# A change to a kernel

A Trainium2 kernel in Tile for eight cores. Each change is traced through the code before it is run; then its result is given, and at the end why.

## The reference

~~~python
import numpy as np
import jax
import jax.numpy as jnp
def _softmax(x, axis=-1):
    return jax.nn.softmax(x, axis=axis)
def _gelu(x):
    return jax.nn.gelu(x, approximate=True)
def _silu(x):
    return jax.nn.silu(x)
def _sigmoid(x):
    return jax.nn.sigmoid(x)
def _layernorm(x, axis=-1, eps=1e-05):
    m = jnp.mean(x, axis=axis, keepdims=True)
    v = jnp.var(x, axis=axis, keepdims=True)
    return (x - m) / jnp.sqrt(v + eps)
def _scatter_add(tgt, idx, src, axis=0):
    return tgt.at[idx].add(src)
def _segment_sum(src, seg, n):
    return jax.ops.segment_sum(src, seg, n)
kernel_name = 'mk_seq_postln_d1_jaxref_r4_957358'
def setup_float32(seed: int=0):
    np.random.seed(seed)
    _w = jnp.asarray
    def _L0_attn_setup():
        import jax, jax.numpy as jnp
        import numpy as np
        N_HEAD = 16
        def _rope_cos_sin(T, D):
            half = D // 2
            i = jnp.arange(half, dtype=jnp.float32)
            alpha = 1.0 / 10000.0 ** (2.0 * i / D)
            ang = jnp.arange(T, dtype=jnp.float32)[:, None] * alpha
            return (jnp.cos(ang), jnp.sin(ang))
        def _apply_rope(t, cos, sin):
            half = t.shape[-1] // 2
            xr, xi = (t[..., :half], t[..., half:])
            return jnp.concatenate([xr * cos - xi * sin, xr * sin + xi * cos], axis=-1)
        key = jax.random.key(0)
        ks = jax.random.split(key, 5)
        B, T, C = (4, 512, 256)
        s = 0.02
        x = jax.random.normal(ks[0], (B, T, C), jnp.float32)
        wq = jax.random.normal(ks[1], (C, C), jnp.float32) * s
        wk = jax.random.normal(ks[2], (C, C), jnp.float32) * s
        wv = jax.random.normal(ks[3], (C, C), jnp.float32) * s
        wp = jax.random.normal(ks[4], (C, C), jnp.float32) * s
        zb = jnp.zeros((C,), jnp.float32)
        return {'x': x, 'wq': wq, 'bq': zb, 'wk': wk, 'bk': zb, 'wv': wv, 'bv': zb, 'wp': wp, 'bp': zb}
    _L0_attn_in = _L0_attn_setup()
    def _L0_ffn_setup():
        import jax, jax.numpy as jnp
        import numpy as np
        TOP_K = 8
        NUM_EXPERTS = 32
        HIDDEN = 256
        EXPERT_DIM = 128
        key = jax.random.key(0)
        k1, k2, k3, k4 = jax.random.split(key, 4)
        hidden_states = jax.random.normal(k1, (1, 512, HIDDEN), dtype=jnp.float32)
        gate_w = jax.random.normal(k2, (NUM_EXPERTS, HIDDEN), dtype=jnp.float32) * 0.02
        gate_up_w = jax.random.normal(k3, (NUM_EXPERTS, 2 * EXPERT_DIM, HIDDEN), dtype=jnp.float32) * 0.02
        down_w = jax.random.normal(k4, (NUM_EXPERTS, HIDDEN, EXPERT_DIM), dtype=jnp.float32) * 0.02
        return {'hidden_states': hidden_states, 'gate_w': gate_w, 'gate_up_w': gate_up_w, 'down_w': down_w}
    _L0_ffn_in = _L0_ffn_setup()
    _d = {'L0_attn_x': _L0_attn_in['x'], 'L0_attn_wq': _L0_attn_in['wq'], 'L0_attn_bq': _L0_attn_in['bq'], 'L0_attn_wk': _L0_attn_in['wk'], 'L0_attn_bk': _L0_attn_in['bk'], 'L0_attn_wv': _L0_attn_in['wv'], 'L0_attn_bv': _L0_attn_in['bv'], 'L0_attn_wp': _L0_attn_in['wp'], 'L0_attn_bp': _L0_attn_in['bp'], 'L0_ffn_gate_w': _L0_ffn_in['gate_w'], 'L0_ffn_gate_up_w': _L0_ffn_in['gate_up_w'], 'L0_ffn_down_w': _L0_ffn_in['down_w']}
    _x0 = _d['L0_attn_x']
    _d['L0_attn_x'] = jax.random.normal(jax.random.fold_in(jax.random.key(0), 1), (16, 512, 256), dtype=_x0.dtype)
    del _x0
    return _d
def reference_float32(L0_attn_x, L0_attn_wq, L0_attn_bq, L0_attn_wk, L0_attn_bk, L0_attn_wv, L0_attn_bv, L0_attn_wp, L0_attn_bp, L0_ffn_gate_w, L0_ffn_gate_up_w, L0_ffn_down_w):
    def _L0_attn_ref(x, wq, bq, wk, bk, wv, bv, wp, bp):
        import jax, jax.numpy as jnp
        import numpy as np
        N_HEAD = 16
        def _rope_cos_sin(T, D):
            half = D // 2
            i = jnp.arange(half, dtype=jnp.float32)
            alpha = 1.0 / 10000.0 ** (2.0 * i / D)
            ang = jnp.arange(T, dtype=jnp.float32)[:, None] * alpha
            return (jnp.cos(ang), jnp.sin(ang))
        def _apply_rope(t, cos, sin):
            half = t.shape[-1] // 2
            xr, xi = (t[..., :half], t[..., half:])
            return jnp.concatenate([xr * cos - xi * sin, xr * sin + xi * cos], axis=-1)
        B, T, C = x.shape
        H = N_HEAD
        D = C // H
        def heads(w, b):
            return (x @ w.T + b).reshape(B, T, H, D).transpose(0, 2, 1, 3)
        q, k, v = (heads(wq, bq), heads(wk, bk), heads(wv, bv))
        cos, sin = _rope_cos_sin(T, D)
        q = _apply_rope(q, cos, sin)
        k = _apply_rope(k, cos, sin)
        scale = 1.0 / np.sqrt(D).astype(np.float32)
        att = jnp.einsum('bhtd,bhsd->bhts', q, k) * scale
        causal = jnp.tril(jnp.ones((T, T), bool))
        att = jnp.where(causal, att, jnp.float32(-jnp.inf))
        att = jax.nn.softmax(att, axis=-1)
        y = jnp.einsum('bhts,bhsd->bhtd', att, v)
        y = y.transpose(0, 2, 1, 3).reshape(B, T, C)
        return y @ wp.T + bp
    def _L0_ffn_ref(hidden_states, gate_w, gate_up_w, down_w):
        import jax, jax.numpy as jnp
        import numpy as np
        TOP_K = 8
        NUM_EXPERTS = 32
        HIDDEN = 256
        EXPERT_DIM = 128
        B, S, H = hidden_states.shape
        x = hidden_states.reshape(-1, H)
        logits = x @ gate_w.T
        probs = jax.nn.softmax(logits.astype(jnp.float32), axis=-1)
        top_w, top_idx = jax.lax.top_k(probs, TOP_K)
        top_w = top_w / jnp.sum(top_w, axis=-1, keepdims=True)
        top_w = top_w.astype(x.dtype)
        comb = jnp.sum(jax.nn.one_hot(top_idx, NUM_EXPERTS, dtype=x.dtype) * top_w[..., None], axis=1)
        def body(acc, ws):
            guw, dw, w_e = ws
            gu = x @ guw.T
            g, u = jnp.split(gu, 2, axis=-1)
            y = u * jax.nn.silu(g) @ dw.T
            return (acc + y * w_e[:, None], None)
        init = jnp.zeros_like(x)
        out, _ = jax.lax.scan(body, init, (gate_up_w, down_w, comb.T))
        return out.reshape(B, S, H)
    x = L0_attn_x
    x = _layernorm(x + _L0_attn_ref(x, L0_attn_wq, L0_attn_bq, L0_attn_wk, L0_attn_bk, L0_attn_wv, L0_attn_bv, L0_attn_wp, L0_attn_bp), axis=-1)
    x = _layernorm(x + _L0_ffn_ref(x, L0_ffn_gate_w, L0_ffn_gate_up_w, L0_ffn_down_w), axis=-1)
    return x
_drawn_inputs = setup_float32
def setup_float32(seed=0):
    import zlib
    import numpy as np
    out = dict(_drawn_inputs(seed))
    spreads = {'L0_attn_bq': (0.0, 0.8),
     'L0_attn_bk': (0.0, 0.8),
     'L0_attn_bv': (0.0, 0.1),
     'L0_attn_bp': (0.0, 0.1)}
    factors = {'L0_attn_wq': 8.0,
     'L0_attn_wk': 8.0,
     'L0_attn_wv': 4.666,
     'L0_ffn_gate_w': 8.0,
     'L0_ffn_gate_up_w': 8.0,
     'L0_ffn_down_w': 8.0}
    for name, (base, spread) in spreads.items():
        noise = np.random.default_rng([zlib.crc32(name.encode()), seed]).standard_normal(out[name].shape)
        drawn = base * np.exp(spread * noise) if base else spread * noise
        out[name] = jnp.asarray(drawn.astype(out[name].dtype))
    for name, factor in factors.items():
        out[name] = (out[name] * factor).astype(out[name].dtype)
    return out
def setup_inputs():
    return {k: jnp.asarray(v).astype(jnp.bfloat16) for k, v in setup_float32(0).items()}
def reference(**inputs):
    out = reference_float32(**{k: v.astype(jnp.float32) for k, v in inputs.items()})
    return jax.tree.map(lambda v: v.astype(jnp.bfloat16), out)
~~~

## The kernel

This version passes the check below.

~~~python
import numpy as np
import ml_dtypes
import concourse.bass as bass
from concourse import mybir
from concourse.kernels.custom_comms.mesh import tile_mesh_allgather_device
F32 = mybir.dt.float32
BF = mybir.dt.bfloat16
ACTF = mybir.ActivationFunctionType
ALU = mybir.AluOpType
AX = mybir.AxisListType
EPS = 1e-5
KAPPA = 0.02 * 16.0
C0 = 13.0
CAP = 64
NC = CAP // 16
Y_BUFS = 2
FR = 63.0 / 128.0
MAGIC = 12582912.0
F16 = mybir.dt.float16
U16 = mybir.dt.uint16
def input_shard_spec():
    return {"L0_attn_x": (("core_a", "core_b", "hbm"), None, None)}
def _tables():
    half = np.arange(8, dtype=np.float64)
    alpha = 1.0 / 10000.0 ** (2.0 * half / 16)
    ang = np.arange(512, dtype=np.float64)[None, :] * alpha[:, None]
    c, s = np.cos(ang), np.sin(ang)
    blk = np.concatenate([c, c, -s, s], 0)
    trig = np.tile(blk, (4, 1)).astype(np.float32)
    expand = np.zeros((128, 256), np.float32)
    for o in range(128):
        h, d = divmod(o, 16)
        base = (h // 4) * 128 + 32 * (h % 4)
        expand[o, base + d] = 1
        expand[o, base + 16 + (d + 8) % 16] = 1
    dq = np.zeros((128, 128), np.float32)
    dk = np.zeros((128, 128), np.float32)
    aq = np.zeros((128, 128), np.float32)
    for i in range(4):
        for d in range(16):
            for r in (d, 16 + d):
                dq[32 * i + r, 32 * i + d] = 0.25
                dk[32 * i + r, 32 * i + d] = 1
        aq[32 * i:32 * i + 32, 32 * i + 16] = -KAPPA / 16.0
    ident = np.eye(128, dtype=np.float32)
    tri = (np.arange(128)[:, None] <= np.arange(128)[None, :]).astype(np.float32)
    tristrict = (np.arange(128)[:, None] < np.arange(128)[None, :]).astype(np.float32)
    ones = np.ones((128, 128), np.float32)
    cb = np.concatenate([ident, tri, expand, dq, dk, aq, tristrict, ones], 1).astype(ml_dtypes.bfloat16)
    krow = np.zeros((128, 1), np.float32)
    krow[16::32] = 1
    p = np.arange(128)
    eoff = np.tile(np.tile(np.arange(32) * CAP + 1, 2)[None, :], (128, 1))
    mask16 = (p[:, None] // 16 == np.arange(8)[None, :])
    rsel = (p[:, None] % 16 == p[None, :] % 16)
    cf = np.concatenate([trig, krow, np.full((128, 4), -0.5), eoff, mask16, rsel], 1).astype(np.float32)
    ia = np.broadcast_to(np.arange(16)[None, :, None], (128, 16, 64)).reshape(128, -1)
    ib = np.broadcast_to(np.arange(NC)[None, :, None] - 64, (128, NC, 64)).reshape(128, -1)
    tk = np.broadcast_to(p[:, None, None] + 128 * np.arange(2)[None, :, None], (128, 2, 32)).reshape(128, -1)
    ch = np.concatenate([ia, ib, tk, rsel], 1).astype(np.float16)
    return cb, cf, ch
def kernel(tc, ins, outs):
    nc = tc.nc
    x, out = ins["L0_attn_x"], outs[0]
    cb_np, cf_np, ch_np = _tables()
    cb_d = nc.inline_tensor(cb_np, name="cb")
    cf_d = nc.inline_tensor(cf_np, name="cf")
    ch_d = nc.inline_tensor(ch_np, name="ch")
    from contextlib import ExitStack
    with ExitStack() as st:
        cp = st.enter_context(tc.tile_pool(name="cp", bufs=1))
        wk_ = st.enter_context(tc.tile_pool(name="wk", bufs=2))
        pp = st.enter_context(tc.tile_pool(name="pp", bufs=2))
        ps_s = st.enter_context(tc.tile_pool(name="ps_s", bufs=3, space=bass.MemoryType.PSUM))
        ps_m = st.enter_context(tc.tile_pool(name="ps_m", bufs=3, space=bass.MemoryType.PSUM))
        ps_y = st.enter_context(tc.tile_pool(name="ps_y", bufs=1, space=bass.MemoryType.PSUM))
        ps_a = st.enter_context(tc.tile_pool(name="ps_a", bufs=1, space=bass.MemoryType.PSUM))
        xT = []
        for b in range(2):
            xT.append(cp.tile([128, 2, 512], BF, name="xT%d" % b))
            if b == 0:
                nc.sync.dma_start_transpose(xT[b][:], x[b])
        cb = cp.tile([128, cb_np.shape[1]], BF, name="cbt")
        nc.scalar.dma_start(cb[:], cb_d[:, :])
        wn = {}
        for n in ("wq", "wk"):
            wn[n] = cp.tile([128, 2, 256], BF, name=n + "n")
            nc.scalar.dma_start(wn[n][:], ins["L0_attn_" + n][:, :].rearrange("(m p) c -> p m c", p=128))
        bcol = cp.tile([128, 3, 2], BF, name="bcol")
        for i, n in enumerate(("bq", "bk", "bv")):
            nc.gpsimd.dma_start(bcol[:, i, :], ins["L0_attn_" + n][:].rearrange("(m p) -> p m", p=128))
        cf = cp.tile([128, cf_np.shape[1]], F32, name="cft")
        nc.scalar.dma_start(cf[:], cf_d[:, :])
        wT = {}
        for n in ("wv", "wp"):
            wT[n] = cp.tile([128, 2, 256], BF, name=n + "T")
            nc.sync.dma_start_transpose(wT[n][:], ins["L0_attn_" + n][:, :])
        nc.sync.dma_start_transpose(xT[1][:], x[1])
        gT = cp.tile([128, 2, 32], BF, name="gT")
        nc.sync.dma_start_transpose(gT[:], ins["L0_ffn_gate_w"][:, :])
        res = cp.tile([128, 8, 256], BF, name="res")
        X = res
        for b in range(2):
            nc.scalar.dma_start(X[:, 4 * b:4 * b + 4, :], x[b].rearrange("(t p) c -> p t c", p=128))
        bpr = cp.tile([128, 256], BF, name="bpr")
        nc.gpsimd.dma_start(bpr[:], ins["L0_attn_bp"][:].unsqueeze(0).to_broadcast([128, 256]))
        ch = cp.tile([128, ch_np.shape[1]], F16, name="cht")
        nc.scalar.dma_start(ch[:], ch_d[:, :])
        guT = cp.tile([128, 2, 8192], BF, name="guT")
        dT = cp.tile([128, 1, 8192], BF, name="dT")
        for i in range(4):
            nc.sync.dma_start_transpose(guT[:, :, i * 2048:(i + 1) * 2048], ins["L0_ffn_gate_up_w"][8 * i:8 * i + 8].rearrange("e r c -> (e r) c"))
            nc.sync.dma_start_transpose(dT[:, :, i * 2048:(i + 1) * 2048], ins["L0_ffn_down_w"][8 * i:8 * i + 8].rearrange("e r c -> (e r) c"))
        o = [0]
        def cut(t, n):
            o[0] += n
            return t[:, o[0] - n:o[0]]
        ident, tri, expand, dq, dk, aq, tris, ones = [cut(cb, n) for n in (128, 128, 256, 128, 128, 128, 128, 128)]
        o[0] = 0
        trig, krow, mhalf, eoff, mask16, rsel = [cut(cf, n) for n in (512, 1, 4, 64, 8, 128)]
        o[0] = 0
        ia, ib, tk, rep16 = [cut(ch, n) for n in (1024, NC * 64, 64, 128)]
        wext = {}
        for n in ("wq", "wk"):
            wext[n] = cp.tile([128, 2, 512], BF, name=n + "x")
            for kc in range(2):
                ps = ps_m.tile([128, 512], F32, name="mm")
                for m in range(2):
                    nc.tensor.matmul(ps[:, m * 256:(m + 1) * 256], wn[n][:, m, kc * 128:(kc + 1) * 128], expand, start=True, stop=True)
                if kc == 0:
                    nc.vector.tensor_copy(wext[n][:, kc, :], ps[:])
                else:
                    nc.scalar.copy(wext[n][:, kc, :], ps[:])
        bext = cp.tile([128, 2, 4], F32, name="bext")
        for i in range(2):
            ps = ps_m.tile([128, 4], F32, name="mm")
            for g in range(4):
                nc.tensor.matmul(ps[:, g:g + 1], expand[:, (g % 2) * 128:(g % 2) * 128 + 128], bcol[:, i, g // 2:g // 2 + 1], start=True, stop=True)
            nc.vector.tensor_copy(bext[:, i, :], ps[:])
        def make_xr():
            bps = ps_m.tile([128, 256], F32, name="mm")
            for kc in range(2):
                nc.tensor.matmul(bps[:], bcol[:, 2, kc:kc + 1].to_broadcast([128, 128]), wT["wp"][:, kc, :], start=kc == 0, stop=kc == 1)
            brow = wk_.tile([128, 256], F32, name="brow", bufs=1)
            nc.vector.tensor_tensor(brow[:], bps[:], bpr[:], ALU.add)
            nc.vector.tensor_copy(BR[0:1, :], brow[0:1, :])
            bhi = wk_.tile([128, 256], BF, name="bhi", bufs=1)
            nc.vector.tensor_copy(bhi[:], brow[:])
            nc.vector.tensor_tensor(BR[32:33, :], brow[32:33, :], bhi[32:33, :], ALU.subtract)
        BR = cp.tile([128, 256], BF, name="BR")
        nc.gpsimd.memset(BR[:], 0.0)
        z = cp.tile([128, 8, 256], BF, name="z")
        zT = [xT[b][:].rearrange("p k s -> p (k s)").rearrange("p (s k) -> p s k", k=2) for b in range(2)]
        idx1 = [cp.tile([128, 8, 34], U16, name="idx1%d" % b) for b in range(2)]
        idx2 = [cp.tile([128, 2, 66], U16, name="idx2%d" % b) for b in range(2)]
        for b in range(2):
            nc.gpsimd.memset(idx1[b][:], 0)
            nc.gpsimd.memset(idx2[b][:], 0)
        def ln_stats(src):
            mv = wk_.tile([128, 2], F32, name="mv")
            bs = wk_.tile([128, 6], F32, name="bs")
            nc.vector.bn_stats(bs[:], src)
            nc.vector.bn_aggr(mv[:], bs[:])
            ve = wk_.tile([128, 1], F32, name="ve")
            nc.vector.tensor_scalar(ve[:], mv[:, 1:2], EPS, None, ALU.add)
            rs = wk_.tile([128, 1], F32, name="rs")
            nc.gpsimd.tensor_tensor(rs[:], ve[:], mhalf[:, 0:1], ALU.pow)
            return mv, rs
        def ln_apply(dst, src, mv, rs):
            nb = wk_.tile([128, 1], F32, name="nb")
            nc.vector.scalar_tensor_tensor(nb[:], mv[:, 0:1], -1.0, rs[:], ALU.mult, ALU.mult)
            nc.scalar.activation(dst, src, ACTF.Identity, scale=rs[:], bias=nb[:])
        rots, vas = {}, {}
        def prep(b):
            rot = {}
            va = wk_.tile([128, 4, 16, 17], BF, name="va")
            nc.gpsimd.memset(va[:, :, :, 16:17], 1.0)
            rots[b], vas[b] = rot, va
            for i, n in enumerate(("wq", "wk")):
                rot[n] = wk_.tile([128, 4, 512], BF, name="rot" + n)
            items = [(g, i) for g in range(4) for i in range(2)]
            qts = {}
            def proj(g, i):
                n = ("wq", "wk")[i]
                ps = ps_m.tile([128, 512], F32, name="mm")
                for kc in range(2):
                    nc.tensor.matmul(ps[:], wext[n][:, kc, g * 128:(g + 1) * 128], xT[b][:, kc, :], start=kc == 0, stop=kc == 1)
                qt = wk_.tile([128, 512], BF, name="qt", bufs=3)
                nc.vector.scalar_tensor_tensor(qt[:], ps[:], bext[:, i, g:g + 1], trig, ALU.add, ALU.mult)
                sq = None
                if i == 0:
                    sq = wk_.tile([128, 512], BF, name="sq")
                    nc.gpsimd.tensor_tensor(sq[:], qt[:], qt[:], ALU.mult)
                qts[g, i] = (qt, sq)
            def rotate(g, i):
                qt, sq = qts.pop((g, i))
                ps2 = ps_m.tile([128, 512], F32, name="mm")
                if i == 0:
                    nc.tensor.matmul(ps2[:], dq, qt[:], start=True, stop=False)
                    nc.tensor.matmul(ps2[:], aq, sq[:], start=False, stop=True)
                    nc.scalar.copy(rot["wq"][:, g, :], ps2[:])
                else:
                    nc.tensor.matmul(ps2[:], dk, qt[:], start=True, stop=True)
                    nc.scalar.activation(rot["wk"][:, g, :], ps2[:], ACTF.Identity, bias=krow)
            def vproj(t):
                ps = ps_m.tile([128, 256], F32, name="mm")
                for kc in range(2):
                    nc.tensor.matmul(ps[:], xT[b][:, kc, t * 128:(t + 1) * 128], wT["wv"][:, kc, :], start=kc == 0, stop=kc == 1)
                nc.scalar.copy(va[:, t, :, 0:16], ps[:].rearrange("p (h d) -> p h d", d=16))
            for n_, it in enumerate(items):
                proj(*it)
                if n_ >= 1:
                    rotate(*items[n_ - 1])
                if n_ % 2 == 1:
                    vproj(n_ // 2)
                yield
            rotate(*items[-1])
            yield
        ready = set()
        def attention(b):
            rot, va = rots[b], vas[b]
            units = []
            for q in range(4):
                per = {0: 8, 1: 4, 2: 2, 3: 2}[q]
                for g0 in range(0, 4, per // 2):
                    for r0 in (0, 2):
                        hs = [4 * (g0 + g) + r0 + r for r in range(2) for g in range(per // 2)]
                        units.append((q, hs, g0 == 0 and r0 == 0, g0 + per // 2 == 4 and r0 == 2))
            yps_of = {}
            pend = []
            def scores(u):
                q, hs, _, _ = u
                per = len(hs)
                nk = q + 1
                stride = 1024 // per
                half = per // 2
                sps = [ps_s.tile([128, 512], F32, name="s") for d in range(2)]
                for kb in range(nk):
                    for k in range(half):
                        for d in range(2):
                            h = hs[d * half + k]
                            r = 32 * (h % 4)
                            o = k * stride + kb * 128
                            nc.tensor.matmul(sps[d][:, o:o + 128], rot["wk"][r:r + 32, h // 4, kb * 128:(kb + 1) * 128], rot["wq"][r:r + 32, h // 4, q * 128:(q + 1) * 128], start=True, stop=True)
                P = pp.tile([128, per, nk * 128], BF, name="P")
                for d in range(2):
                    nc.scalar.activation(P[:, d * half:(d + 1) * half, :], sps[d][:].rearrange("p (j c) -> p j c", j=half)[:, :, 0:nk * 128], ACTF.Exp, bias=-C0)
                nc.vector.tensor_tensor(P[:, :, q * 128:(q + 1) * 128], P[:, :, q * 128:(q + 1) * 128], tri.unsqueeze(1).to_broadcast([128, per, 128]), ALU.mult)
                return P
            def pv(u, P):
                q, hs, first, last = u
                nk = q + 1
                if first:
                    yps_of[q] = ps_y.tile([128, 16, 17], F32, name="yps")
                yps = yps_of[q]
                for j, h in enumerate(hs):
                    for kb in range(nk):
                        nc.tensor.matmul(yps[:, h, :], P[:, j, kb * 128:(kb + 1) * 128], va[:, kb, h, :], start=first and j == 0 and kb == 0, stop=kb == nk - 1, skip_group_check=True)
                if last:
                    finish(q, yps)
            def finish(q, yps):
                rl = wk_.tile([128, 16, 1], F32, name="rl")
                nc.vector.reciprocal(rl[:], yps[:, :, 16:17])
                ysb = wk_.tile([128, 16, 16], BF, name="ysb")
                nc.vector.tensor_tensor(ysb[:], yps[:, :, 0:16], rl[:].to_broadcast([128, 16, 16]), ALU.mult)
                tails.append([lambda: tail0(q, ysb), lambda: tail1(q), lambda: tail2(q), lambda: tail3(q)])
            tails = []
            hold = {}
            def tail0(q, ysb):
                yTp = ps_m.tile([128, 2, 128], BF, name="mm")
                for kc in range(2):
                    nc.tensor.transpose(yTp[:, kc, :], ysb[:, kc * 8:(kc + 1) * 8, :].rearrange("p h d -> p (h d)"), ident)
                yT = wk_.tile([128, 2, 128], BF, name="yT")
                nc.scalar.copy(yT[:], yTp[:])
                hold[q] = yT
            def tail1(q):
                yT = hold[q]
                pr = ps_a.tile([128, 256], F32, name="acc")
                nc.tensor.matmul(pr[:], ident, X[:, 4 * b + q, :], start=True, stop=False)
                nc.tensor.matmul(pr[:], ones, BR[:], start=False, stop=False)
                for kc in range(2):
                    nc.tensor.matmul(pr[:], yT[:, kc, :], wT["wp"][:, kc, :], start=False, stop=kc == 1)
                hold[q] = (pr,) + ln_stats(pr[:])
            def tail2(q):
                pr, mv, rs = hold[q]
                ln_apply(z[:, 4 * b + q, :], pr[:], mv, rs)
            def tail3(q):
                ps = ps_m.tile([128, 2, 128], BF, name="mm")
                for kc in range(2):
                    nc.tensor.transpose(ps[:, kc, :], z[:, 4 * b + q, kc * 128:(kc + 1) * 128], ident)
                nc.scalar.copy(zT[b][:, q * 128:(q + 1) * 128, :].rearrange("p t k -> p k t"), ps[:])
                ready.add(4 * b + q)
            def run_tail():
                if tails:
                    tails[0].pop(0)()
                    if not tails[0]:
                        tails.pop(0)
            prev = None
            for u in units:
                P = scores(u)
                if prev is not None:
                    pv(*prev)
                run_tail()
                prev = (u, P)
                yield
            pv(*prev)
            yield
            while tails:
                run_tail()
                yield
        state = {}
        def route(u):
            b, par = u // 2, u % 2
            st_ = state[u] = {}
            zu = zT[b][:, par * 256:(par + 1) * 256, :]
            lg = ps_m.tile([128, 2, 32], F32, name="mm")
            for t in range(2):
                for kc in range(2):
                    nc.tensor.matmul(lg[:, t, :], zu[:, t * 128:(t + 1) * 128, kc], gT[:, kc, :], start=kc == 0, stop=kc == 1)
            t8 = wk_.tile([128, 2, 8], F32, name="t8")
            sel = wk_.tile([128, 2, 32], F32, name="sel")
            M = wk_.tile([128, 2, 32], BF, name="M")
            for t in range(2):
                nc.vector.max(t8[:, t, :], lg[:, t, :])
            for t in range(2):
                nc.vector.match_replace(sel[:, t, :], t8[:, t, :], lg[:, t, :], -3e38)
            nc.vector.tensor_tensor(M[:], sel[:], lg[:], ALU.not_equal)
            pos = ps_m.tile([128, 2, 32], F32, name="mm")
            nc.tensor.matmul(pos[:], tris, M[:], start=True, stop=True)
            ls = wk_.tile([128, 2, 32], F32, name="ls")
            nc.vector.tensor_tensor(ls[:], lg[:], t8[:, :, 0:1].to_broadcast([128, 2, 32]), ALU.subtract)
            ex = wk_.tile([128, 2, 32], F32, name="ex")
            nc.scalar.activation(ex[:], ls[:], ACTF.Exp)
            yield
            c = wk_.tile([128, 64], F32, name="c")
            posf = pos[:].rearrange("p t e -> p (t e)")
            Mf = M[:].rearrange("p t e -> p (t e)")
            nc.vector.tensor_scalar(c[:], posf, 1.0 / 16, -7.5 / 16, ALU.mult, ALU.add)
            nc.vector.tensor_scalar(c[:], c[:], MAGIC, MAGIC, ALU.add, ALU.subtract)
            rm = wk_.tile([128, 64], F16, name="rm")
            nc.vector.scalar_tensor_tensor(rm[:], c[:], -16.0, posf, ALU.mult, ALU.add)
            cm = wk_.tile([128, 64], F16, name="cm")
            nc.vector.scalar_tensor_tensor(cm[:], Mf, -64.0, c[:], ALU.mult, ALU.add)
            A = wk_.tile([128, 16, 64], F16, name="A")
            nc.vector.tensor_tensor(A[:], ia.rearrange("p (r e) -> p r e", r=16), rm[:].unsqueeze(1).to_broadcast([128, 16, 64]), ALU.is_equal)
            B = wk_.tile([128, NC, 64], F16, name="B")
            nc.vector.tensor_tensor(B[:], ib.rearrange("p (r e) -> p r e", r=NC), cm[:].unsqueeze(1).to_broadcast([128, NC, 64]), ALU.is_equal)
            nc.vector.tensor_tensor(B[:], B[:], tk.unsqueeze(1).to_broadcast([128, NC, 64]), ALU.mult)
            key = wk_.tile([128, 2, 32], F32, name="key")
            nc.vector.tensor_tensor(key[:], pos[:], eoff.rearrange("p (t e) -> p t e", t=2), ALU.add)
            yield
            ip = ps_m.tile([16, 32, 2, NC], F32, name="mm")
            for e in range(32):
                for t in range(2):
                    nc.tensor.matmul(ip[:, e, t, :], A[:, :, t * 32 + e], B[:, :, t * 32 + e], start=e == 0 and t == 0, stop=True, skip_group_check=True)
            i16 = wk_.tile([16, 64 * NC], F16, name="i16")
            nc.vector.tensor_copy(i16[:], ip[:].rearrange("p e t c -> p (e t c)"))
            ipr = ps_m.tile([128, 64 * NC], F32, name="mm")
            nc.tensor.matmul(ipr[:], rep16[0:16, :], i16[:], start=True, stop=True)
            nc.vector.tensor_copy(idx1[par][:, :, 0:32], ipr[:].rearrange("p (i c) -> p i c", c=32))
            st_["idx"] = True
            yield
            wm = wk_.tile([128, 2, 32], F32, name="wm")
            nc.vector.tensor_tensor(wm[:], ex[:], M[:], ALU.mult)
            sm = wk_.tile([128, 2], F32, name="sm")
            nc.vector.reduce_sum(sm[:], wm[:], AX.X)
            nc.vector.reciprocal(sm[:], sm[:])
            nc.vector.tensor_tensor(wm[:], wm[:], sm[:].unsqueeze(2).to_broadcast([128, 2, 32]), ALU.mult)
            nc.vector.scalar_tensor_tensor(key[:], wm[:], FR, key[:], ALU.mult, ALU.add)
            nc.vector.tensor_tensor(key[:], key[:], M[:], ALU.mult)
            k8 = wk_.tile([128, 2, 8], F32, name="k8")
            for t in range(2):
                nc.vector.max(k8[:, t, :], key[:, t, :])
            s8 = wk_.tile([128, 2, 8], F32, name="s8")
            nc.vector.tensor_scalar(s8[:], k8[:], MAGIC, MAGIC + 1, ALU.add, ALU.subtract)
            w8 = wk_.tile([128, 2, 8], F32, name="w8", bufs=3)
            nc.vector.scalar_tensor_tensor(w8[:], k8[:], -1.0, s8[:], ALU.add, ALU.subtract)
            nc.vector.tensor_scalar(w8[:], w8[:], 0.5 / FR, None, ALU.mult)
            D = wk_.tile([128, 16, 8], F32, name="D")
            nc.vector.tensor_tensor(D[:], s8[:].rearrange("p t j -> p (t j)").unsqueeze(2).to_broadcast([128, 16, 8]), mask16.unsqueeze(1).to_broadcast([128, 16, 8]), ALU.mult)
            ip2 = ps_m.tile([128, 128], F32, name="mm")
            nc.tensor.matmul(ip2[:], rsel, D[:].rearrange("p a c -> p (a c)"), start=True, stop=True)
            nc.vector.tensor_copy(idx2[par][:, :, 0:64], ip2[:].rearrange("p (t c) -> p t c", t=2))
            yield
            st_["w8"] = w8
            routed.add(u)
        routed, done = set(), set()
        def experts(u):
            b, par = u // 2, u % 2
            zu = zT[b][:, par * 256:(par + 1) * 256, :]
            st_ = state[u]
            xg = {}
            def gather(i):
                xg[i] = wk_.tile([128, 516, 2], BF, name="xg", bufs=3)
                nc.gpsimd.indirect_copy(xg[i][:].rearrange("p s k -> p (s k)").bitcast(F32), zu.rearrange("p s k -> p (s k)").bitcast(F32), idx1[par][:, i, 0:33], i_know_this_is_slow=True)
            gather(0)
            gather(1)
            y = wk_.tile([128, 2, 32 * CAP, 2], BF, name="y", bufs=Y_BUFS)
            st_["y"] = y
            hs = {}
            def gu(k):
                e0 = 2 * k
                xi = xg[k // 2]
                gp = ps_m.tile([128, 2, 2, 128], F32, name="mm")
                for m in range(2):
                    for v in range(2):
                        s0 = ((e0 + v) % 4) * 128
                        for kc in range(2):
                            nc.tensor.matmul(gp[:, m, v, :], guT[:, kc, (e0 + v) * 256 + m * 128:(e0 + v) * 256 + (m + 1) * 128], xi[:, s0:s0 + 128, kc], start=kc == 0, stop=kc == 1)
                th = wk_.tile([128, 2, 128], BF, name="th")
                nc.scalar.activation(th[:], gp[:, 0, :, :], ACTF.Tanh, scale=0.5)
                a1 = wk_.tile([128, 2, 128], BF, name="a1")
                nc.vector.scalar_tensor_tensor(a1[:], th[:], 1.0, gp[:, 0, :, :], ALU.add, ALU.mult)
                h = wk_.tile([128, 2, 128], BF, name="h", bufs=3)
                nc.vector.tensor_tensor(h[:], a1[:], gp[:, 1, :, :], ALU.mult)
                hs[k] = h
            def down(k):
                e0 = 2 * k
                h = hs.pop(k)
                op = ps_m.tile([128, 2, 2, 2, CAP], F32, name="mm")
                for m in range(2):
                    for v in range(2):
                        nc.tensor.matmul(op[:, m, :, v, :], dT[:, 0, (e0 + v) * 256 + m * 128:(e0 + v) * 256 + (m + 1) * 128], h[:, v, :].rearrange("p (t s) -> p t s", t=2), start=True, stop=True)
                for t in range(2):
                    dst = y[:, t, e0 * CAP:(e0 + 2) * CAP, :].rearrange("p s m -> p m s")
                    nc.scalar.copy(dst, op[:, :, t, :, :].rearrange("p m v s -> p m (v s)"))
            for k in range(16):
                gu(k)
                if k >= 1:
                    down(k - 1)
                if k % 2 == 1 and k // 2 + 2 < 8:
                    gather(k // 2 + 2)
                yield
            down(15)
            done.add(u)
            yield
        def combine(u):
            b, par = u // 2, u % 2
            y, w8 = state[u]["y"], state[u]["w8"]
            ygs = {}
            def ygather(t):
                yg = wk_.tile([128, 2, 516, 2], BF, name="yg")
                for i in range(2):
                    nc.gpsimd.indirect_copy(yg[:, i].rearrange("p s k -> p (s k)").bitcast(F32), y[:, t].rearrange("p s k -> p (s k)").bitcast(F32), idx2[par][:, t, 32 * i:32 * i + 33], i_know_this_is_slow=True)
                ygs[t] = yg
            wds = []
            for t in range(2):
                Wd = wk_.tile([128, 8, 128], BF, name="Wd")
                nc.gpsimd.tensor_tensor(Wd[:], ident.unsqueeze(1).to_broadcast([128, 8, 128]), w8[:, t, :].unsqueeze(2).to_broadcast([128, 8, 128]), ALU.mult)
                wds.append(Wd)
            ygather(0)
            ygather(1)
            yield
            for t in range(2):
                yw = wk_.tile([128, 1024, 2], BF, name="yw", bufs=1)
                for i in range(2):
                    wp_ = ps_m.tile([128, 512], F32, name="mm")
                    nc.tensor.matmul(wp_[:], ones, wds[t][:, 4 * i:4 * i + 4, :].rearrange("p j t -> p (j t)"), start=True, stop=True)
                    nc.vector.tensor_tensor(yw[:, 512 * i:512 * i + 512, :], ygs[t][:, i, 0:512, :], wp_[:].unsqueeze(2).to_broadcast([128, 512, 2]), ALU.mult)
                    yield
                po = ps_a.tile([128, 2, 128], F32, name="acc")
                pof = po[:].rearrange("p k c -> p (k c)")
                nc.tensor.matmul(pof, ident, z[:, 2 * u + t, :], start=True, stop=False, skip_group_check=True)
                for kc in range(2):
                    for j in range(8):
                        nc.tensor.matmul(po[:, kc, :], yw[:, j * 128:(j + 1) * 128, kc], ident, start=False, stop=j == 7, skip_group_check=True)
                mv, rs = ln_stats(pof)
                yield
                ln_apply(res[:, 2 * u + t, :], pof, mv, rs)
                yield
        every = [nc.dram_tensor("every%d" % b, [8, 128, 1024], BF) for b in range(2)]
        mine = [nc.dram_tensor("mine%d" % b, [128, 1024], BF) for b in range(2)]
        def send(b):
            nc.sync.dma_start(mine[b][:, :], res[:, 4 * b:4 * b + 4, :].rearrange("p t c -> p (t c)"))
            tile_mesh_allgather_device(tc, every[b][:, :, :], mine[b][:, :], replica_groups=[list(range(8))])
            for r in range(8):
                eng = nc.sync if r % 2 == 0 else nc.scalar
                eng.dma_start(out[2 * r + b].rearrange("(t p) c -> p t c", p=128), every[b][r].rearrange("p (t c) -> p t c", c=256))
        def drain(*gens):
            gens = list(gens)
            while gens:
                for g_ in list(gens):
                    try:
                        next(g_)
                    except StopIteration:
                        gens.remove(g_)
        def stream_a():
            yield from attention(0)
            yield from attention(1)
        def stream_r():
            for u in range(4):
                while not {2 * u, 2 * u + 1} <= ready or (u >= 2 and u - 2 not in done):
                    yield
                if u == 1:
                    nc.sync.dma_start(every[0][0][:, 0:2], cb[:, 0:2])
                yield from route(u)
        def stream_e():
            for u in range(4):
                while u not in routed:
                    yield
                yield from experts(u)
        def stream_c():
            for u in range(4):
                while u not in done:
                    yield
                yield from combine(u)
                if u % 2 == 1:
                    send(u // 2)
        drain(prep(0))
        make_xr()
        drain(stream_a(), prep(1), stream_r(), stream_e(), stream_c())
~~~

## The check

Each version is built for the chip and then run in the instruction-level simulator with its race detector on. The run must end, and the outputs must be finite and agree with the reference within bounds. A version can fail by a data race, a semaphore race, a deadlock, NaN or inf, wrong values, a read of memory that it has not written, or a refusal by the build. The simulator fills memory that was never written with NaN and refuses most reads of bytes that still belong to an earlier tile. Tile gives a tile its slot at its first write; tiles of one tag take their slots in the order in which the code first writes them, while other ready work may be reordered; a deadlock over slots is found when the kernel is built.

## Change 1, to the kernel above

~~~diff
--- before.py
+++ after.py
@@ -217,6 +217,7 @@
             rotate(*items[-1])
             yield
         ready = set()
+        started = set()
         def attention(b):
             rot, va = rots[b], vas[b]
             units = []
@@ -297,6 +298,7 @@
                         tails.pop(0)
             prev = None
             for u in units:
+                started.add(4 * b + u[0] - 1)
                 P = scores(u)
                 if prev is not None:
                     pv(*prev)
@@ -373,16 +375,17 @@
                 nc.vector.max(k8[:, t, :], key[:, t, :])
             s8 = wk_.tile([128, 2, 8], F32, name="s8")
             nc.vector.tensor_scalar(s8[:], k8[:], MAGIC, MAGIC + 1, ALU.add, ALU.subtract)
-            w8 = wk_.tile([128, 2, 8], F32, name="w8", bufs=3)
+            w8 = wk_.tile([128, 2, 8], F32, name="w8")
             nc.vector.scalar_tensor_tensor(w8[:], k8[:], -1.0, s8[:], ALU.add, ALU.subtract)
-            nc.vector.tensor_scalar(w8[:], w8[:], 0.5 / FR, None, ALU.mult)
+            wb = wk_.tile([128, 2, 8], BF, name="wb", bufs=3)
+            nc.vector.tensor_scalar(wb[:], w8[:], 0.5 / FR, None, ALU.mult)
             D = wk_.tile([128, 16, 8], F32, name="D")
             nc.vector.tensor_tensor(D[:], s8[:].rearrange("p t j -> p (t j)").unsqueeze(2).to_broadcast([128, 16, 8]), mask16.unsqueeze(1).to_broadcast([128, 16, 8]), ALU.mult)
             ip2 = ps_m.tile([128, 128], F32, name="mm")
             nc.tensor.matmul(ip2[:], rsel, D[:].rearrange("p a c -> p (a c)"), start=True, stop=True)
             nc.vector.tensor_copy(idx2[par][:, :, 0:64], ip2[:].rearrange("p (t c) -> p t c", t=2))
             yield
-            st_["w8"] = w8
+            st_["w8"] = wb
             routed.add(u)
         routed, done = set(), set()
         def experts(u):
@@ -391,10 +394,10 @@
             st_ = state[u]
             xg = {}
             def gather(i):
-                xg[i] = wk_.tile([128, 516, 2], BF, name="xg", bufs=3)
+                xg[i] = wk_.tile([128, 516, 2], BF, name="xg", bufs=6)
                 nc.gpsimd.indirect_copy(xg[i][:].rearrange("p s k -> p (s k)").bitcast(F32), zu.rearrange("p s k -> p (s k)").bitcast(F32), idx1[par][:, i, 0:33], i_know_this_is_slow=True)
-            gather(0)
-            gather(1)
+            for i in range(4):
+                gather(i)
             y = wk_.tile([128, 2, 32 * CAP, 2], BF, name="y", bufs=Y_BUFS)
             st_["y"] = y
             hs = {}
@@ -428,8 +431,8 @@
                 gu(k)
                 if k >= 1:
                     down(k - 1)
-                if k % 2 == 1 and k // 2 + 2 < 8:
-                    gather(k // 2 + 2)
+                if k % 2 == 1 and k // 2 + 4 < 8:
+                    gather(k // 2 + 4)
                 yield
             down(15)
             done.add(u)
@@ -438,24 +441,25 @@
             b, par = u // 2, u % 2
             y, w8 = state[u]["y"], state[u]["w8"]
             ygs = {}
-            def ygather(t):
-                yg = wk_.tile([128, 2, 516, 2], BF, name="yg")
-                for i in range(2):
-                    nc.gpsimd.indirect_copy(yg[:, i].rearrange("p s k -> p (s k)").bitcast(F32), y[:, t].rearrange("p s k -> p (s k)").bitcast(F32), idx2[par][:, t, 32 * i:32 * i + 33], i_know_this_is_slow=True)
-                ygs[t] = yg
-            wds = []
-            for t in range(2):
-                Wd = wk_.tile([128, 8, 128], BF, name="Wd")
-                nc.gpsimd.tensor_tensor(Wd[:], ident.unsqueeze(1).to_broadcast([128, 8, 128]), w8[:, t, :].unsqueeze(2).to_broadcast([128, 8, 128]), ALU.mult)
-                wds.append(Wd)
-            ygather(0)
-            ygather(1)
-            yield
+            pace = 0 if u == 3 else 3
+            def ygather(t, i):
+                if i == 0:
+                    ygs[t] = wk_.tile([128, 2, 516, 2], BF, name="yg")
+                nc.gpsimd.indirect_copy(ygs[t][:, i].rearrange("p s k -> p (s k)").bitcast(F32), y[:, t].rearrange("p s k -> p (s k)").bitcast(F32), idx2[par][:, t, 32 * i:32 * i + 33], i_know_this_is_slow=True)
+            if u == 3:
+                for t in range(2):
+                    for i in range(2):
+                        ygather(t, i)
             for t in range(2):
                 yw = wk_.tile([128, 1024, 2], BF, name="yw", bufs=1)
                 for i in range(2):
+                    if u != 3:
+                        ygather(t, i)
+                    for _ in range(pace):
+                        yield
                     wp_ = ps_m.tile([128, 512], F32, name="mm")
-                    nc.tensor.matmul(wp_[:], ones, wds[t][:, 4 * i:4 * i + 4, :].rearrange("p j t -> p (j t)"), start=True, stop=True)
+                    for j in range(4):
+                        nc.tensor.matmul(wp_[:, j * 128:(j + 1) * 128], w8[:, t, 4 * i + j:4 * i + j + 1].to_broadcast([128, 128]), ident, start=True, stop=True)
                     nc.vector.tensor_tensor(yw[:, 512 * i:512 * i + 512, :], ygs[t][:, i, 0:512, :], wp_[:].unsqueeze(2).to_broadcast([128, 512, 2]), ALU.mult)
                     yield
                 po = ps_a.tile([128, 2, 128], F32, name="acc")
@@ -487,6 +491,10 @@
         def stream_a():
             yield from attention(0)
             yield from attention(1)
+        def stream_p():
+            while 1 not in started:
+                yield
+            yield from prep(1)
         def stream_r():
             for u in range(4):
                 while not {2 * u, 2 * u + 1} <= ready or (u >= 2 and u - 2 not in done):
@@ -508,4 +516,4 @@
                     send(u // 2)
         drain(prep(0))
         make_xr()
-        drain(stream_a(), prep(1), stream_r(), stream_e(), stream_c())
+        drain(stream_a(), stream_p(), stream_r(), stream_e(), stream_c())
~~~

### Trace

1. The diff in order.
 - `started` is a new Python set, and attention adds `4 * b + u[0] - 1` to it for every unit.
 - In route, `w8` becomes a two-slot F32 temporary. The new `wb` (BF, 3 slots) holds the scaled weights and is stored in `st_["w8"]`.
 - `xg` goes from 3 to 6 slots. Four gathers come first, and later ones run four ahead.
 - In combine, `Wd`/`wds` go. `ygather(t, i)` now does one half, and for u < 3 it is issued piece by piece with three idle rounds after each. The weight broadcast becomes four matmuls per `wp_` bank.
 - `prep(1)` is wrapped in `stream_p`, which waits for `1 in started`.

2. Does `stream_p` start, and before attention(1) needs `rots[1]`? One attention has 2 + 4 + 8 + 8 = 22 units, one per round of `drain`. The first q=2 unit comes in round 7 and adds 0 + 2 - 1 = 1. `stream_p` stands after `stream_a`, so prep(1) runs its eight items in rounds 7 to 14 and the last rotate in round 15. Attention(0) has its trailing `pv` in round 23 and its last tails in rounds 24 to 27, so attention(1) begins in round 28 and finds `rots[1]` and its contents written. prep(1) reads `xT[1]` by round 15, while tail3 of b=1 first overwrites that tile after round 28.

3. `wb` and its producer: `nc.vector.tensor_scalar(wb[:], w8[:], 0.5 / FR, None, ALU.mult)` writes all [128,2,8] values in BF. The old `Wd` was BF too (ident times w8), so the rounding is the same. F32 `w8` has no reader after this line, so two slots serve. For `wb`, unit 3 reuses unit 0's slot; the readers of unit 0 are the combine matmuls, timed in step 7.

4. Broadcast matmuls: the stationary operand is `w8[:, t, 4 * i + j:4 * i + j + 1].to_broadcast([128, 128])`, i.e. lhsT[k, m] = w[k], and the moving operand is `ident`. The product gives out[m, n] = w[n] on every partition, which is what ones times Wd gave. Both operands are BF in SBUF, and only dim 0 steps partitions. Four `start=True` matmuls share one bank at columns 0, 128, 256, 384. The Trainium skill's PSUM page says `first_mm` clears bits over the bank and leaves data, and nothing accumulates here, so all four blocks survive. The output is 512 F32, one bank.

5. Space: `xg` is 516*2*2 = 2064 bytes a slot, so three more cost 6192. `Wd` returns 2 * 2048 = 4096. The growth is about 2 KiB. Constants sum to near 80.6 KB, the work pool to near 102.4 KB and P to 4 KB, about 187 KB against about 213 KB usable. There is room. PSUM pools are unchanged at 3+3+1+1 banks.

6. `xg` order: the first trip writes gathers 0 to 3; after k=1 comes gather 4, after k=3 gather 5, after k=5 gather 6, after k=7 gather 7. gu(k) reads `xg[k // 2]`, always gathered earlier. Gather 6 takes slot 0, whose readers gu(0), gu(1) precede it in code. Nothing circular arises. `idx1[par]` is read by the last gather at k=7; its next writer is route(u+2), which waits for `u - 2 in done`, so this table stays safe.

7. `idx2[par]` is a persistent tile shared by units u and u+2. Formerly both gathers of combine were traced before its first yield. Now they are spread over many rounds. Can route(u+2) overwrite the table between them? Count rounds for u=0.
 - Within an attention, q0's tails run in local rounds 3 to 6, q1's in 7 to 10. So ready 0 is added in round 6 and ready 1 in round 10.
 - route(0) has its segments in rounds 10, 11, 12, 13 and adds `routed` in 14. experts(0) runs k=0..15 in rounds 14 to 29; `down(15)` and `done.add(0)` come in round 30. combine(0), later in the list, starts in round 30.
 - route(1) waits for ready 3 (round 27), runs in 27 to 30, and ends in 31.
 - route(2) needs {4, 5} and done 0. Attention(1) starts in 28, so ready 5 comes at local round 10, i.e. round 37. Its segments are 37, 38, 39, 40; the fourth holds `nc.vector.tensor_copy(idx2[par][:, :, 0:64], ...)` with par = 0, so in round 40.
 - combine(0): `ygather(0, 0)` in 30, pace yields in 30, 31, 32, matmul in 33; `ygather(0, 1)` in 34, matmul in 37; accumulation and `ln_stats` in 38; `ln_apply` in 39; `ygather(1, 0)` in 40, `ygather(1, 1)` in 44.

8. In round 40 the order is `stream_a(), stream_p(), stream_r(), stream_e(), stream_c()`, so route(2)'s copy into `idx2[0]` is traced first and `ygather(1, 0)` after it. The read `idx2[par][:, t, 32 * i:32 * i + 33]` with t=1 therefore takes unit 2's slots, as does `ygather(1, 1)`. Tile orders accesses by traced order, so the gather waits for the new write: no race, just the wrong table. Nothing in the `while` of `stream_r` tests whether combine(u-2) has gathered; it tests only `u - 2 not in done`, and done means experts.

9. What do the values become? `y` of unit 0 has every one of 32*CAP slots written by its `down` calls, and unit 2's indices are in range, so the gather returns finite numbers. They are other tokens' expert outputs, weighted with unit 0's own `wb`. Tokens 128 to 255 of unit 0 get the wrong FFN sum on every core. With gate_up and down weights scaled by 8, that sum is no small part of the layer norm's input.

10. Unit 1 likewise: experts(1) runs 31 to 46 and is done in 47; combine(0) ends in round 50 and combine(1) starts there, with `ygather(1, 0)` in 60. Ready 7 comes in 54, so route(3) writes `idx2[1]` in 57. The same fault follows. Units 2 and 3 have no later route.

11. Remaining: for `wb`, unit 3's first write in round 57 follows combine(0)'s last read in 47. For `y`, unit 2's first write comes in experts(2), which starts in 48, after round 44's last gather of unit 0. `yg` has two slots whose readers precede each reuse. No deadlock is seen.

12. Weighing: build, space, ordering and the broadcast hold. The stale-table fault is fixed by trace order, hence certain on any schedule. The run should end with finite outputs whose second half of units 0 and 1 differs from the reference.

Verdict before the run: it gives wrong values (chance of passing: 4 in 100).

### Result

The version gave wrong values.

~~~text
AssertionError: relative error 6.821735e-01 > 2e-2
assert 0.682173456072953 < 0.02
~~~

## Trying a fix

Steps 7, 8 and 10 found this fault: the relative error 6.821735e-01 against 2e-2 comes from late `ygather(1, i)` calls reading `idx2[par]` after `route(u+2)` rewrote it. A repair must keep each unit's table; one table per unit leaves the paced gathers and the rounds alone.

~~~diff
--- before.py
+++ after.py
@@ -153,7 +153,8 @@
         zT = [xT[b][:].rearrange("p k s -> p (k s)").rearrange("p (s k) -> p s k", k=2) for b in range(2)]
         idx1 = [cp.tile([128, 8, 34], U16, name="idx1%d" % b) for b in range(2)]
-        idx2 = [cp.tile([128, 2, 66], U16, name="idx2%d" % b) for b in range(2)]
+        idx2 = [cp.tile([128, 2, 66], U16, name="idx2%d" % b) for b in range(4)]
         for b in range(2):
             nc.gpsimd.memset(idx1[b][:], 0)
+        for b in range(4):
             nc.gpsimd.memset(idx2[b][:], 0)
         def ln_stats(src):
@@ -384,5 +385,5 @@
             ip2 = ps_m.tile([128, 128], F32, name="mm")
             nc.tensor.matmul(ip2[:], rsel, D[:].rearrange("p a c -> p (a c)"), start=True, stop=True)
-            nc.vector.tensor_copy(idx2[par][:, :, 0:64], ip2[:].rearrange("p (t c) -> p t c", t=2))
+            nc.vector.tensor_copy(idx2[u][:, :, 0:64], ip2[:].rearrange("p (t c) -> p t c", t=2))
             yield
             st_["w8"] = wb
@@ -446,5 +447,5 @@
                 if i == 0:
                     ygs[t] = wk_.tile([128, 2, 516, 2], BF, name="yg")
-                nc.gpsimd.indirect_copy(ygs[t][:, i].rearrange("p s k -> p (s k)").bitcast(F32), y[:, t].rearrange("p s k -> p (s k)").bitcast(F32), idx2[par][:, t, 32 * i:32 * i + 33], i_know_this_is_slow=True)
+                nc.gpsimd.indirect_copy(ygs[t][:, i].rearrange("p s k -> p (s k)").bitcast(F32), y[:, t].rearrange("p s k -> p (s k)").bitcast(F32), idx2[u][:, t, 32 * i:32 * i + 33], i_know_this_is_slow=True)
             if u == 3:
                 for t in range(2):
~~~

Each table now has one writer after its memset, so no later route can replace a unit's slots. Two more tables cost 528 bytes per partition before padding, well inside the room in step 5. The closest remaining reuse is `y`: unit 1's last gather is traced in round 64, unit 3's first `down` in 66. The index and weight slots stay in order, so a hidden second fault is unlikely. Chance of passing: 91 in 100.

The patched version passed the check.

The run confirms that a table per unit suffices with change 1 otherwise intact; the patched version was not run on a chip. It tests the three hunks together, not how close the reuse of `y` is. The patch cures the fault and adds no order: it gives up only SBUF for two tables and keeps the paced gathers. A gate in `stream_r` on combine(u-2)'s last gather would also do, with more order.

## Why change 1 failed

The rule comes from the code: an overwrite of a persistent tile must be traced after the last read of the old contents. Before the change, combine traced all four gathers before its first `yield`, which protected the table although the gate waited only for experts. The order is fixed in the built kernel, so a chip would read the newer table too.

The trace in hindsight. Step 8 decided it, on the round counts of step 7; step 10 holds for unit 1 as well.

The patched version's pass shows no second fault behind the doubts closed in steps 2 to 6 and 11, since it keeps the broadcast matmuls, the six `xg` slots, the three `wb` slots and `stream_p`. No step rested on unprinted lines.

To carry over. When a change spreads reads of a reused persistent table over later generator rounds, count in which round the next writer is traced. It must come after the last of those reads, by a gate or by the round counts; otherwise the new contents need a table of their own. Tile's ordering prevents the race but not the read of the newer contents.
